# Two adjacency-matmul graph layers, each with residual and layer norm

A Trainium2 kernel in raw Bass, and a series of changes to it. Each change is traced through the code, then its result is given.

Sixteen turns of 512 nodes form the first pass and sixteen more the second. In each turn `sync` streams adjacency tiles into a ring, `act` and the vector engine split each unit into two float32r parts `a1` and `a2`, and the tensor engine accumulates three partial products in PSUM. During the first pass the finished columns `y1` and `y2` already feed second-layer partial sums, which go to the DRAM tensor `partial` and return through `parts_in`. A group's bias, residual and layer norm run beside the matmuls of the turns after it, shared by the vector engine, `act` and `pool`, with twelve of the steps counted on `chain`. Explicit semaphores order the engines, `a1_ready`, `a2_ready` and `units_used` for the units and `chain`, `root_ready`, `norm_ready`, `y1_ready` and `y2_ready` for the norm.

## The reference

~~~python
import numpy as np
import jax
import jax.numpy as jnp
def _softmax(x, axis=-1):
    return jax.nn.softmax(x, axis=axis)
def _gelu(x):
    return jax.nn.gelu(x, approximate=True)
def _silu(x):
    return jax.nn.silu(x)
def _sigmoid(x):
    return jax.nn.sigmoid(x)
def _layernorm(x, axis=-1, eps=1e-05):
    m = jnp.mean(x, axis=axis, keepdims=True)
    v = jnp.var(x, axis=axis, keepdims=True)
    return (x - m) / jnp.sqrt(v + eps)
def _scatter_add(tgt, idx, src, axis=0):
    return tgt.at[idx].add(src)
def _segment_sum(src, seg, n):
    return jax.ops.segment_sum(src, seg, n)
kernel_name = 'mk_adj_resnorm_d2_adj_r2_8fed75'
def setup_inputs(seed: int=0):
    np.random.seed(seed)
    _w = jnp.asarray
    def _rec_inputs():
        import jax
        import jax.numpy as jnp
        _gk = jax.random.key(seed)
        x = -0.0005207 + 1.001 * jax.random.normal(jax.random.fold_in(_gk, 1), (8192, 128), jnp.float32)
        _a = jax.random.bernoulli(jax.random.fold_in(_gk, 2), 0.000976562, (8192, 8192))
        _a = jnp.logical_or(_a, jnp.eye(8192, dtype=bool))
        _af = _a.astype(jnp.float32)
        _af = _af * jax.random.uniform(jax.random.fold_in(_gk, 3), (8192, 8192), jnp.float32, 0.05, 1)
        adj = _af
        return (x, adj)
    x, adj = _rec_inputs()
    def _L0_gnn_setup():
        import jax, jax.numpy as jnp
        import numpy as np
        IN_DIM = 128
        OUT_DIM = 128
        N = 8192
        key = jax.random.key(seed)
        k_x, k_adj, k_w, k_b = jax.random.split(key, 4)
        x = jax.random.normal(k_x, (N, IN_DIM), dtype=jnp.float32)
        adj = jax.random.uniform(k_adj, (N, N), dtype=jnp.float32)
        bound = 1.0 / np.sqrt(2 * IN_DIM)
        W = jax.random.uniform(k_w, (OUT_DIM, 2 * IN_DIM), dtype=jnp.float32, minval=-bound, maxval=bound)
        b = jax.random.uniform(k_b, (OUT_DIM,), dtype=jnp.float32, minval=-bound, maxval=bound)
        return {'x': x, 'adj': adj, 'W': W, 'b': b}
    _L0_gnn_all = _L0_gnn_setup()
    _L0_gnn_in = {k: v for k, v in _L0_gnn_all.items() if k in ('W', 'b')}
    del _L0_gnn_all
    def _L1_gnn_setup():
        import jax, jax.numpy as jnp
        import numpy as np
        ALPHA = 0.1
        N, F = (8192, 128)
        key = jax.random.key(seed)
        k1, k2, k3 = jax.random.split(key, 3)
        x = jax.random.normal(k1, (N, F), dtype=jnp.float32)
        adj = jax.random.uniform(k2, (N, N), dtype=jnp.float32)
        h = jax.random.normal(k3, (N, F), dtype=jnp.float32)
        return {'x': x, 'adj': adj, 'h': h}
    _L1_gnn_all = _L1_gnn_setup()
    _L1_gnn_in = {k: v for k, v in _L1_gnn_all.items() if k in ('h',)}
    del _L1_gnn_all
    return {'x': x, 'adj': adj, 'L0_gnn_W': _L0_gnn_in['W'], 'L0_gnn_b': _L0_gnn_in['b'], 'L1_gnn_h': _L1_gnn_in['h']}
def reference(x, adj, L0_gnn_W, L0_gnn_b, L1_gnn_h):
    import jax
    import jax.numpy as jnp
    def _L0_gnn_ref(x, adj, W, b):
        import jax, jax.numpy as jnp
        import numpy as np
        IN_DIM = 128
        OUT_DIM = 128
        N = 8192
        h_N = jnp.matmul(adj, x)
        h_cat = jnp.concatenate([x, h_N], axis=-1)
        out = jnp.maximum(jnp.einsum('nd,od->no', h_cat, W) + b, 0.0)
        return out
    def _L1_gnn_ref(x, adj, h):
        import jax, jax.numpy as jnp
        import numpy as np
        ALPHA = 0.1
        N, F = (8192, 128)
        return (1.0 - ALPHA) * (adj @ x) + ALPHA * h
    x = _layernorm(x + _L0_gnn_ref(x, adj, L0_gnn_W, L0_gnn_b), axis=-1)
    x = _layernorm(x + _L1_gnn_ref(x, adj, L1_gnn_h), axis=-1)
    return x
_drawn_inputs = setup_inputs
def setup_inputs(seed=0):
    import zlib
    import numpy as np
    out = dict(_drawn_inputs(seed))
    spreads = {}
    factors = {}
    for name, (base, spread) in spreads.items():
        noise = np.random.default_rng([zlib.crc32(name.encode()), seed]).standard_normal(out[name].shape)
        drawn = base * np.exp(spread * noise) if base else spread * noise
        out[name] = jnp.asarray(drawn.astype(out[name].dtype))
    for name, factor in factors.items():
        out[name] = (out[name] * factor).astype(out[name].dtype)
    return out
~~~

## The kernel

This version passes the check below.

~~~python
from contextlib import ExitStack
import concourse.bass as bass
from concourse import mybir
F32 = mybir.dt.float32
F32R = mybir.dt.float32r
ALU = mybir.AluOpType
ACT = mybir.ActivationFunctionType
P = 128
NODES = 8192
FEAT = 128
GROUP = 512
GROUPS = NODES // GROUP
SUPERS = 8
PER_SUPER = GROUPS // SUPERS
LAG = GROUPS // 2
LAG_SUPER = SUPERS // 2
BLOCKS = GROUP // P
TILES = GROUPS
UNIT = 2 * GROUP
RAW_SLOTS = 4
SPLIT_SLOTS = 4
CHUNKS = 4
EPS = 1e-5
ALPHA = 0.1
CHAIN = 12
def second_pass_tiles(sup):
    return list(range((sup + LAG_SUPER if sup < LAG_SUPER else sup) * PER_SUPER, TILES))
class Body:
    def __init__(self, layer, sup, n, prev):
        self.layer, self.sup, self.n, self.prev = layer, sup, n, prev
        first = sup * PER_SUPER
        self.shared, self.extra = [], []
        if layer == 0:
            self.g = n
            own = list(range(first, TILES))
            self.shared = list(range(first))
            if sup < LAG_SUPER:
                self.base = n * (2 * TILES)
                self.stores = n
            else:
                self.extra = list(range(first - LAG, first))
                self.base = n * (2 * TILES + 2 * LAG) + (-LAG * 2 * LAG)
                self.stores = n * 2 + -LAG
        else:
            self.g = n - GROUPS
            own = second_pass_tiles(sup)
            before = PASS1_UNITS + sum(PER_SUPER * 2 * len(second_pass_tiles(s)) for s in range(sup))
            self.base = n * (2 * len(own)) + (before - (GROUPS + first) * 2 * len(own))
        self.tiles = ([("own", j) for j in own[:-2]] + [("shared", j) for j in self.shared[:-2]]
                      + [("extra", j) for j in self.extra] + [("shared", j) for j in self.shared[-2:]]
                      + [("own", j) for j in own[-2:]])
        self.units = 2 * len(self.tiles)
        self.after_extra = self.units - 8
        self.after_shared = self.units - 4
        self.late = layer == 1 and sup > 0
        if layer == 1:
            self.first2 = (self.base - PASS1_UNITS) // 2
    def slot(self, t):
        return t % RAW_SLOTS if self.layer == 0 else RING[(self.first2 + t) % len(RING)]
    def loaded(self, t):
        if self.layer == 0:
            return self.base * (16 // (2 * RAW_SLOTS)) + 16 * (t // RAW_SLOTS + 2)
        rounds = (self.first2 + t) // len(RING) + 1
        if self.slot(t) >= RAW_SLOTS:
            return 16 * rounds
        return 16 * (1 + PASS1_UNITS // (2 * RAW_SLOTS) + rounds)
PASS1_UNITS = GROUPS * 2 * TILES + (GROUPS - LAG) * 2 * LAG
PARTIAL_STORES = GROUPS + (GROUPS - LAG)
UNITS = PASS1_UNITS + sum(PER_SUPER * 2 * len(second_pass_tiles(s)) for s in range(SUPERS))
RING = [4, 5, 6, 7, 8, 9, 0, 1, 10, 2, 3]
DEPTH = 4
def turns(eng, run, last_apart=False):
    for n in range(PER_SUPER):
        run(Body(0, 0, n, 0 if n else None))
    for sup in range(1, SUPERS - 1 if last_apart else SUPERS):
        with eng.Fori(sup * PER_SUPER, (sup + 1) * PER_SUPER) as n:
            run(Body(0, sup, n, 0))
    if last_apart:
        for n in range(GROUPS - PER_SUPER, GROUPS):
            run(Body(0, SUPERS - 1, n, 0))
    for n in range(GROUPS, 2 * GROUPS):
        run(Body(1, (n - GROUPS) // PER_SUPER, n, 1 if n > GROUPS else 0))
def positive(value):
    return not isinstance(value, int) or value > 0
def resnorm_kernel(nc, xp, xt, at, w, bias, ht, out, partial):
    ctx = ExitStack()
    with ctx:
        def sb(name, shape, dt=F32):
            return ctx.enter_context(nc.sbuf_tensor(name, shape, dt))
        def sem(name):
            return ctx.enter_context(nc.semaphore(name))
        y1 = sb("y1", [P, NODES], F32R)
        y2 = sb("y2", [P, NODES], F32R)
        y1f, y2f = (t[:, :].bitcast(F32) for t in (y1, y2))
        raw = sb("raw", [P, RAW_SLOTS, 2 * UNIT])
        a1 = sb("a1", [P, SPLIT_SLOTS, UNIT], F32R)
        a2 = sb("a2", [P, SPLIT_SLOTS, UNIT], F32R)
        a1f = a1[:, :, :].bitcast(F32)
        wt = sb("wt", [P, 2, FEAT])
        biasb = sb("biasb", [P, FEAT])
        side = sb("side", [P, GROUP])
        ident = side[:, :P]
        hT = sb("hT", [P, GROUP])
        sumT = sb("sumT", [P, GROUP])
        part = sb("part", [P, GROUP])
        xs = sb("xs", [P, GROUP])
        res = sb("res", [P, GROUP])
        nrm = sb("nrm", [P, GROUP])
        stats = sb("stats", [P, BLOCKS, 6])
        small = sb("small", [P, 15, BLOCKS])
        (msum, mdif, m2, nmean, within, half, between, var, root, inv, square, term, factor, rstd, shift) = (
            small[:, k, :] for k in range(15))
        with nc.sbuf_tensor("xparts", [P, GROUPS, 2, GROUP], F32R) as xparts:
            pass
        spare = sb("spare", [P, GROUPS // 2, 2 * UNIT])
        parts_in = [spare[:, GROUPS // 2 - 1, k * GROUP:(k + 1) * GROUP] for k in range(DEPTH)]
        xf = xparts[:, :, :, :].bitcast(F32)
        xflat = xf.rearrange("p g h c -> p (g h c)")
        acc = ctx.enter_context(nc.psum_tensor("acc", [P, 2 * GROUP], F32))
        acc2 = ctx.enter_context(nc.psum_tensor("acc2", [P, GROUP], F32))
        acc1 = ctx.enter_context(nc.psum_tensor("acc1", [P, GROUP], F32))
        z = ctx.enter_context(nc.psum_tensor("z", [P, GROUP], F32))
        const_loaded = sem("const_loaded")
        ident_zero = sem("ident_zero")
        ident_ready = sem("ident_ready")
        slot_loaded = [sem(f"slot_loaded{k}") for k in range(len(RING))]
        x1_ready = sem("x1_ready")
        x2_ready = sem("x2_ready")
        a1_ready = sem("a1_ready")
        a2_ready = sem("a2_ready")
        units_used = sem("units_used")
        xt_loaded = sem("xt_loaded")
        h_loaded = sem("h_loaded")
        xs_ready = sem("xs_ready")
        sum0_ready = sem("sum0_ready")
        sum1_ready = sem("sum1_ready")
        z_ready = sem("z_ready")
        chain = sem("chain")
        biased = sem("biased")
        root_ready = sem("root_ready")
        norm_ready = sem("norm_ready")
        y1_ready = sem("y1_ready")
        y2_ready = sem("y2_ready")
        part_ready = sem("part_ready")
        part_stored = sem("part_stored")
        part_loaded = [sem(f"part_loaded{k}") for k in range(DEPTH)]
        mid_loaded = sem("mid_loaded")
        mid_added = sem("mid_added")
        mid_ready = sem("mid_ready")
        out_stored = [sem(f"out_stored{k}") for k in range(DEPTH)]
        last_stored = sem("last_stored")
        block = ctx.enter_context(nc.Block())
        def half_of(slot, half_):
            cols = slice(half_ * UNIT, (half_ + 1) * UNIT)
            return raw[:, slot, cols] if slot < RAW_SLOTS else spare[:, slot - RAW_SLOTS, cols]
        def norm_buffer(n):
            return (res, nrm, hT, part)[n % DEPTH]
        def moment_steps(eng, n):
            def step3():
                eng.wait_ge(chain, n * CHAIN + 2)
                eng.tensor_tensor(msum, stats[:, :, 1], stats[:, :, 4], ALU.add)
                eng.tensor_tensor(mdif, stats[:, :, 1], stats[:, :, 4], ALU.subtract)
                eng.tensor_tensor(m2, stats[:, :, 2], stats[:, :, 5], ALU.add).then_inc(chain, 1)
            def step4():
                eng.wait_ge(chain, n * CHAIN + 3)
                eng.tensor_scalar(nmean, msum, -0.5, None, ALU.mult)
                eng.tensor_scalar(within, m2, 1.0 / FEAT, EPS, ALU.mult, ALU.add)
                eng.tensor_scalar(half, mdif, 0.5, None, ALU.mult).then_inc(chain, 1)
            def step5():
                eng.wait_ge(chain, n * CHAIN + 4)
                eng.tensor_tensor(between, half, half, ALU.mult).then_inc(chain, 1)
            def step6():
                eng.wait_ge(chain, n * CHAIN + 5)
                eng.tensor_tensor(var, within, between, ALU.add).then_inc(chain, 1)
            return [step3, step4, step5, step6]
        def root_steps(eng, n):
            def step8():
                eng.wait_ge(chain, n * CHAIN + 7)
                eng.tensor_tensor(square, inv, inv, ALU.mult).then_inc(chain, 1)
            def step9():
                eng.wait_ge(chain, n * CHAIN + 8)
                eng.tensor_tensor(term, square, var, ALU.mult).then_inc(chain, 1)
            def step10():
                eng.wait_ge(chain, n * CHAIN + 9)
                eng.tensor_scalar(factor, term, -0.5, 1.5, ALU.mult, ALU.add).then_inc(chain, 1)
            def step11():
                eng.wait_ge(chain, n * CHAIN + 10)
                eng.tensor_tensor(rstd, factor, inv, ALU.mult).then_inc(chain, 1)
            def step12():
                eng.wait_ge(chain, n * CHAIN + 11)
                eng.tensor_tensor(shift, nmean, rstd, ALU.mult).then_inc(chain, 1)
            return [step8, step9, step10, step11, step12]
        def chunk(tile, c, part_):
            return tile[:, c * (GROUPS // CHUNKS):(c + 1) * (GROUPS // CHUNKS), part_, :]
        def blocks(tile):
            return tile[:, :].rearrange("p (b f) -> p b f", b=BLOCKS)
        @block.sync
        def _(sp):
            for c in range(CHUNKS):
                sp.dma_start(raw[:, c, :], xp[c]).then_inc(slot_loaded[c], 16)
            ahead = [(g - GROUPS, j) for g in range(GROUPS, 2 * GROUPS)
                     for _, j in Body(1, (g - GROUPS) // PER_SUPER, g, 1).tiles]
            def second_pass_load(i):
                slot = RING[i % len(RING)]
                if i >= len(RING):
                    sp.wait_ge(a2_ready, PASS1_UNITS + 2 * (i - len(RING)) + 2)
                elif slot < RAW_SLOTS:
                    sp.wait_ge(a2_ready, PASS1_UNITS - 2 * (RAW_SLOTS - slot) + 2)
                else:
                    done = last_turn.tiles.index(("shared", 2 * (slot - RAW_SLOTS) + 1))
                    sp.wait_ge(units_used, last_turn.base + 2 * done + 2)
                tile = at[ahead[i][0], ahead[i][1]]
                place = raw[:, slot, :] if slot < RAW_SLOTS else spare[:, slot - RAW_SLOTS, :]
                sp.dma_start(place, tile).then_inc(slot_loaded[slot], 16)
            last_turn = Body(0, SUPERS - 1, GROUPS - 1, 0)
            early = RING.index(0)
            def turn(b):
                if b.layer == 1:
                    for t in range(len(b.tiles)):
                        if b.first2 + t >= early:
                            second_pass_load(b.first2 + t)
                    return
                for t, (kind, j) in enumerate(b.tiles):
                    tile = at[b.n + -LAG, j] if kind == "extra" else at[b.g, j]
                    sp.lower_val(tile.offset * 4)
                    if isinstance(b.n, int) and b.n == 0 and t < RAW_SLOTS:
                        sp.wait_ge(x2_ready, t + 1)
                    else:
                        sp.wait_ge(a2_ready, b.base + (2 * t - 2 * RAW_SLOTS + 2))
                    sp.dma_start(raw[:, b.slot(t), :], tile).then_inc(slot_loaded[b.slot(t)], 16)
                    if isinstance(b.n, int) and b.n == GROUPS - 1 and t >= 7 and t % 2 == 1 and (t - 7) // 2 < early:
                        second_pass_load((t - 7) // 2)
            turns(sp, turn, last_apart=True)
            for n in (2 * GROUPS - 2, 2 * GROUPS - 1):
                sp.wait_ge(norm_ready, n + 1)
                sp.dma_start(out[n - GROUPS], blocks(norm_buffer(n))).then_inc(last_stored, 16)
            sp.wait_ge(last_stored, 2 * 16)
        @block.scalar
        def _(act):
            for c in range(CHUNKS):
                act.wait_ge(slot_loaded[c], 16)
                act.activation(chunk(xparts, c, 0), raw[:, c, :].rearrange("p (g c) -> p g c", g=GROUPS // CHUNKS),
                               ACT.Copy).then_inc(x1_ready, 1)
            def sum0_out(n):
                act.activation(sumT[:, :], acc[:, bass.ds(n % 2 * GROUP, GROUP)], ACT.Copy).then_inc(sum0_ready, 1)
            def root_step(n):
                act.wait_ge(chain, n * CHAIN + 6)
                act.activation(root, var, ACT.Sqrt).then_inc(root_ready, 1)
            def norm_step(n, layer, halves=(0, 1)):
                for half_ in halves:
                    if half_ == 0:
                        act.wait_ge(chain, n * CHAIN + CHAIN)
                        if layer == 0 and positive(n):
                            act.wait_ge(y2_ready, n)
                    before, after = (res, nrm) if layer == 0 else (norm_buffer(n), norm_buffer(n))
                    for k in range(half_ * BLOCKS // 2, (half_ + 1) * BLOCKS // 2):
                        last = act.activation(blocks(after)[:, k, :], blocks(before)[:, k, :], ACT.Identity,
                                              bias=shift[:, k:k + 1], scale=rstd[:, k:k + 1])
                if halves[-1] == 1:
                    last.then_inc(norm_ready, 1)
            def y1_step(n):
                act.wait_ge(norm_ready, n + 1)
                act.activation(y1[:, bass.ds(n * GROUP, GROUP)], nrm[:, :], ACT.Copy).then_inc(y1_ready, 1)
            def turn(b):
                prev = b.n + -1
                for u in range(b.units):
                    if u % 2 == 0:
                        act.wait_ge(slot_loaded[b.slot(u // 2)], b.loaded(u // 2))
                    if not (isinstance(b.n, int) and b.n == 0 and u < SPLIT_SLOTS):
                        act.wait_ge(units_used, b.base + (u - SPLIT_SLOTS + 1))
                    act.activation(a1[:, u % SPLIT_SLOTS, :], half_of(b.slot(u // 2), u % 2),
                                   ACT.Copy).then_inc(a1_ready, 1)
                    if u == 2 and b.prev == 0:
                        act.wait_ge(units_used, b.base)
                        if positive(prev):
                            act.wait_ge(z_ready, prev)
                        sum0_out(prev)
                    if b.shared and not b.extra and u == b.after_shared + 2:
                        act.wait_ge(units_used, b.base + b.after_shared)
                        act.wait_ge(part_stored, b.stores * 16)
                        act.activation(part[:, :], acc1[:, :], ACT.Copy).then_inc(part_ready, 1)
                    if b.prev == 0:
                        if u == (13 if b.layer == 0 else 8):
                            root_step(prev)
                        for half_ in range(2):
                            if u == (18 if b.layer == 0 else 10) + half_:
                                norm_step(prev, 0, halves=(half_,))
                        if u == (20 if b.layer == 0 else 11):
                            y1_step(prev)
                    if b.late:
                        if u == 1:
                            root_step(b.n + -2)
                        for half_ in range(2):
                            if u == min(3 + half_, b.units - 1):
                                norm_step(b.n + -2, 1, halves=(half_,))
            turns(act, turn)
            root_step(2 * GROUPS - 2)
            norm_step(2 * GROUPS - 2, 1)
            root_step(2 * GROUPS - 1)
        @block.vector
        def _(dve):
            for c in range(CHUNKS):
                dve.wait_ge(x1_ready, c + 1)
                dve.tensor_tensor(chunk(xparts, c, 1), raw[:, c, :].rearrange("p (g c) -> p g c", g=GROUPS // CHUNKS),
                                  chunk(xf, c, 0), ALU.subtract).then_inc(x2_ready, 1)
            def sum1_out(n):
                dve.wait_ge(part_loaded[n % DEPTH], (n - GROUPS) // DEPTH * 16 + 16)
                dve.tensor_tensor(sumT[:, :], acc[:, bass.ds(n % 2 * GROUP, GROUP)], parts_in[n % DEPTH],
                                  ALU.add).then_inc(sum1_ready, 1)
            def steps(n, layer, late=False, hurry=False):
                def done(ins):
                    ins.then_inc(chain, 1)
                def bias_step():
                    if positive(n):
                        dve.wait_ge(norm_ready, n)
                    dve.wait_ge(const_loaded, 32)
                    dve.wait_ge(z_ready, n + 1)
                    dve.tensor_tensor(blocks(res), blocks(z), biasb[:, :].unsqueeze(1).broadcast_to([P, BLOCKS, FEAT]),
                                      ALU.add).then_inc(biased, 1)
                def step1():
                    dve.wait_ge(xs_ready, n + 1)
                    if layer == 0:
                        dve.wait_ge(biased, n + 1)
                        done(dve.scalar_tensor_tensor(res[:, :], res[:, :], 0.0, xs[:, :], ALU.max, ALU.add))
                    else:
                        dve.wait_ge(chain, n * CHAIN)
                        if n - GROUPS < DEPTH:
                            dve.wait_ge(y2_ready, GROUPS)
                            dve.wait_ge(part_stored, PARTIAL_STORES * 16)
                        else:
                            dve.wait_ge(out_stored[n % DEPTH], (n - GROUPS) // DEPTH * 16)
                        dve.wait_ge(z_ready, n + 1)
                        done(dve.scalar_tensor_tensor(norm_buffer(n)[:, :], z[:, :], 1.0 - ALPHA, xs[:, :], ALU.mult, ALU.add))
                def step2():
                    dve.wait_ge(chain, n * CHAIN + 1)
                    source = res if layer == 0 else norm_buffer(n)
                    for k in range(BLOCKS):
                        last = dve.bn_stats(stats[:, k, :], blocks(source)[:, k, :])
                    done(last)
                def split_step():
                    dve.wait_ge(y1_ready, n + 1)
                    at_n = bass.ds(n * GROUP, GROUP)
                    dve.tensor_tensor(y2[:, at_n], nrm[:, :], y1f[:, at_n], ALU.subtract).then_inc(y2_ready, 1)
                def step7():
                    dve.wait_ge(root_ready, n + 1)
                    done(dve.reciprocal(inv, root))
                if hurry:
                    return ([(4, bias_step), (5, step1), (6, step2)] + list(zip((7, 7, 7, 7), moment_steps(dve, n)))
                            + [(9, step7)] + list(zip((9, 9, 9, 9, 9), root_steps(dve, n))) + [(12, split_step)])
                if layer == 0:
                    return ([(7, bias_step), (8, step1), (9, step2)] + list(zip((10, 11, 11, 12), moment_steps(dve, n)))
                            + [(14, step7)] + list(zip((15, 15, 16, 16, 17), root_steps(dve, n))) + [(21, split_step)])
                return [(1, step7)] if late else [(3, step1), (4, step2)]
            def turn(b):
                prev = b.n + -1
                todo = steps(prev, b.prev, hurry=b.layer == 1 and b.prev == 0) if b.prev is not None else []
                if b.late:
                    todo = steps(b.n + -2, 1, late=True) + todo
                for u in range(b.units):
                    dve.wait_ge(a1_ready, b.base + (u + 1))
                    dve.tensor_tensor(a2[:, u % SPLIT_SLOTS, :],
                                      half_of(b.slot(u // 2), u % 2),
                                      a1f[:, u % SPLIT_SLOTS, :], ALU.subtract).then_inc(a2_ready, 1)
                    for when, step in todo:
                        if min(when, b.units - 1) == u:
                            step()
                    if u == 1 and b.prev == 1:
                        dve.wait_ge(units_used, b.base)
                        dve.wait_ge(z_ready, prev)
                        sum1_out(prev)
                    if b.extra and u == b.after_extra + 1:
                        dve.wait_ge(units_used, b.base + b.after_extra)
                        dve.wait_ge(mid_loaded, (b.n - LAG) * 16 + 16)
                        dve.tensor_tensor(part[:, :], acc2[:, :], part[:, :], ALU.add).then_inc(mid_added, 1)
                    if b.extra and u == b.after_extra + 2:
                        dve.wait_ge(mid_added, b.n - (LAG - 1))
                        dve.wait_ge(h_loaded, b.n * 32 + (16 - LAG * 32))
                        dve.scalar_tensor_tensor(part[:, :], hT[:, :], ALPHA / (1.0 - ALPHA), part[:, :],
                                                 ALU.mult, ALU.add).then_inc(mid_ready, 1)
                    if b.extra and u == b.after_shared + 2:
                        dve.wait_ge(units_used, b.base + b.after_shared)
                        dve.wait_ge(h_loaded, b.n * 32 + (32 - LAG * 32))
                        dve.wait_ge(part_stored, b.stores * 16 + 16)
                        dve.scalar_tensor_tensor(part[:, :], hT[:, :], ALPHA / (1.0 - ALPHA), acc1[:, :],
                                                 ALU.mult, ALU.add).then_inc(part_ready, 1)
            turns(dve, turn)
            dve.wait_ge(units_used, UNITS)
            dve.wait_ge(z_ready, 2 * GROUPS - 1)
            sum1_out(2 * GROUPS - 1)
            n = 2 * GROUPS - 1
            for _, step in steps(n - 1, 1, late=True):
                step()
            for step in root_steps(dve, n - 1):
                step()
            for _, step in steps(n, 1):
                step()
            for step in moment_steps(dve, n):
                step()
            for _, step in steps(n, 1, late=True):
                step()
            for step in root_steps(dve, n):
                step()
            dve.wait_ge(chain, n * CHAIN + CHAIN)
            for k in range(BLOCKS):
                rows = blocks(norm_buffer(n))[:, k, :]
                last = dve.tensor_scalar(rows, rows, rstd[:, k:k + 1], shift[:, k:k + 1], ALU.mult, ALU.add)
            last.then_inc(norm_ready, 1)
        @block.tensor
        def _(pe):
            def x_parts(step):
                cols = slice(step % BLOCKS * FEAT, (step % BLOCKS + 1) * FEAT)
                return xparts[:, step // BLOCKS, 0, cols], xparts[:, step // BLOCKS, 1, cols]
            def y_parts(step):
                cols = slice(step * FEAT, (step + 1) * FEAT)
                return y1[:, cols], y2[:, cols]
            def three(dst, parts, slot, half_, first, last):
                w1, w2 = parts
                cols = slice(half_ * GROUP, (half_ + 1) * GROUP)
                pe.matmul(dst, w1, a1[:, slot, cols], start=first, stop=False)
                pe.matmul(dst, w2, a1[:, slot, cols], start=False, stop=False)
                return pe.matmul(dst, w1, a2[:, slot, cols], start=False, stop=last)
            def epilogue(n, layer):
                if layer == 0:
                    pe.wait_ge(const_loaded, 32)
                    pe.wait_ge(xt_loaded, n * 16 + 16)
                    pe.wait_ge(sum0_ready, n + 1)
                    for k in range(BLOCKS):
                        rows = slice(k * P, (k + 1) * P)
                        pe.matmul(z[:, rows], side[:, rows], wt[:, 0, :], start=True, stop=False)
                        last = pe.matmul(z[:, rows], sumT[:, rows], wt[:, 1, :], start=False, stop=True)
                else:
                    pe.wait_ge(ident_ready, 1)
                    pe.wait_ge(sum1_ready, n - (GROUPS - 1))
                    for k in range(BLOCKS):
                        rows = slice(k * P, (k + 1) * P)
                        last = pe.transpose(z[:, rows], sumT[:, rows], ident)
                last.then_inc(z_ready, 1)
            def turn(b):
                own = acc[:, bass.ds(b.n % 2 * GROUP, GROUP)]
                for t, (kind, j) in enumerate(b.tiles):
                    if isinstance(b.n, int) and b.n == 0 and j % (TILES // CHUNKS) == 0:
                        pe.wait_ge(x2_ready, j // (TILES // CHUNKS) + 1)
                    if kind == "shared" and j == b.shared[0]:
                        pe.wait_ge(y2_ready, b.shared[-1])
                        pe.wait_ge(part_ready, b.n - 1)
                    if kind == "shared" and j == b.shared[-1]:
                        pe.wait_ge(y2_ready, len(b.shared))
                    if b.layer == 1 and isinstance(b.n, int):
                        if t == 0:
                            pe.wait_ge(y2_ready, GROUPS - 1)
                        if j == GROUPS - 1:
                            pe.wait_ge(y2_ready, GROUPS)
                    for half_ in range(2):
                        u = 2 * t + half_
                        slot = u % SPLIT_SLOTS
                        pe.wait_ge(a2_ready, b.base + (u + 1))
                        for s in range(2):
                            step = j * BLOCKS + 2 * half_ + s
                            sub = (half_, s)
                            if kind == "extra":
                                last = three(acc2[:, :], y_parts(step), slot, s,
                                             (j, sub) == (b.extra[0], (0, 0)), (j, sub) == (b.extra[-1], (1, 1)))
                                continue
                            last = three(own, x_parts(step) if b.layer == 0 else y_parts(step), slot, s,
                                         (t, sub) == (0, (0, 0)), (t, sub) == (len(b.tiles) - 1, (1, 1)))
                            if kind == "shared":
                                last = three(acc1[:, :], y_parts(step), slot, s,
                                             (j, sub) == (b.shared[0], (0, 0)), (j, sub) == (b.shared[-1], (1, 1)))
                        last.then_inc(units_used, 1)
                    if b.prev == 1 - t:
                        epilogue(b.n + -1, b.prev)
            turns(pe, turn)
            pe.wait_ge(chain, (2 * GROUPS - 2) * CHAIN + 1)
            epilogue(2 * GROUPS - 1, 1)
        @block.gpsimd
        def _(pool):
            pool.dma_start(wt[:, :, :], w).then_inc(const_loaded, 16)
            pool.dma_start(biasb[:, :], bias).then_inc(const_loaded, 16)
            pool.memset(part[:, :], 0.0).then_inc(part_ready, 1)
            pool.wait_ge(part_ready, 1)
            for g in range(PER_SUPER):
                pool.dma_start(partial[g], part[:, :]).then_inc(part_stored, 16)
            pool.wait_ge(x2_ready, CHUNKS)
            def turn(b):
                first = isinstance(b.n, int) and b.n == 0
                at_g = bass.ds(b.g * GROUP, GROUP)
                if b.layer == 0:
                    if not first:
                        pool.wait_ge(z_ready, b.n)
                    pool.dma_start(side[:, :], xt[:, at_g]).then_inc(xt_loaded, 16)
                    if b.extra:
                        pool.dma_start(hT[:, :], ht[:, bass.ds(b.n * GROUP + -LAG * GROUP, GROUP)]).then_inc(h_loaded, 16)
                        pool.wait_ge(part_stored, b.stores * 16)
                        pool.dma_start(part[:, :], partial[b.n + -LAG]).then_inc(mid_loaded, 16)
                        pool.wait_ge(mid_ready, b.n - (LAG - 1))
                    if not first:
                        pool.wait_ge(chain, b.n * CHAIN + (1 - CHAIN))
                    pool.tensor_tensor(xs[:, :], xflat[:, bass.ds(b.g * (2 * GROUP), GROUP)],
                                       xflat[:, bass.ds(b.g * (2 * GROUP) + GROUP, GROUP)], ALU.add).then_inc(xs_ready, 1)
                    if b.extra:
                        pool.dma_start(partial[b.n + -LAG], part[:, :]).then_inc(part_stored, 16)
                        pool.dma_start(hT[:, :], ht[:, at_g]).then_inc(h_loaded, 16)
                    if b.shared:
                        pool.wait_ge(part_ready, b.n)
                        pool.dma_start(partial[b.g], part[:, :]).then_inc(part_stored, 16)
                else:
                    if b.late:
                        for step in root_steps(pool, b.n - 2):
                            step()
                    if isinstance(b.n, int) and b.n == GROUPS:
                        pool.wait_ge(z_ready, GROUPS)
                        pool.memset(ident, 0.0).then_inc(ident_zero, 1)
                        pool.wait_ge(ident_zero, 1)
                        pool.affine_select(out=ident, in_=ident, compare_op=ALU.not_equal, fill=1.0,
                                           base=0, pattern=[[-1, P]], channel_multiplier=1).then_inc(ident_ready, 1)
                        pool.wait_ge(part_stored, PARTIAL_STORES * 16)
                        pool.wait_ge(units_used, PASS1_UNITS)
                        for n in range(GROUPS, GROUPS + DEPTH - 1):
                            load_part(n)
                    else:
                        pool.wait_ge(sum1_ready, b.n - GROUPS)
                    if b.n + DEPTH - 1 < 2 * GROUPS:
                        load_part(b.n + DEPTH - 1)
                    if b.prev == 1:
                        for step in moment_steps(pool, b.n - 1):
                            step()
                    pool.wait_ge(chain, b.n * CHAIN + (1 - CHAIN))
                    if isinstance(b.n, int) and b.n == GROUPS:
                        pool.wait_ge(y2_ready, GROUPS)
                    pool.tensor_tensor(xs[:, :], y1f[:, at_g], y2f[:, at_g], ALU.add).then_inc(xs_ready, 1)
                    if b.late:
                        store(b.n - 2)
            def load_part(n):
                pool.dma_start(parts_in[n % DEPTH], partial[n - GROUPS]).then_inc(part_loaded[n % DEPTH], 16)
            def store(n):
                pool.wait_ge(norm_ready, n + 1)
                pool.dma_start(out[n - GROUPS], blocks(norm_buffer(n))).then_inc(out_stored[n % DEPTH], 16)
            turns(pool, turn)
            for n in range(2 * GROUPS - DEPTH, 2 * GROUPS):
                pool.wait_ge(out_stored[n % DEPTH], (GROUPS // DEPTH - (n >= 2 * GROUPS - 2)) * 16)
def kernel(x, adj, L0_gnn_W, L0_gnn_b, L1_gnn_h):
    import numpy as np
    import concourse.bacc as bacc
    from concourse.bass_utils import run_bass_kernel_spmd
    x, adj, w, b, h = (np.asarray(a) for a in (x, adj, L0_gnn_W, L0_gnn_b, L1_gnn_h))
    c = np.ascontiguousarray
    arrays = {
        "xp": c(x.reshape(CHUNKS, -1, P, FEAT).transpose(0, 2, 1, 3)).reshape(CHUNKS, P, -1),
        "xt": c(x.T),
        "ht": c(h.T),
        "at": c(adj.reshape(GROUPS, GROUP, TILES, BLOCKS, P).transpose(0, 2, 4, 3, 1)).reshape(
            GROUPS, TILES, P, BLOCKS * GROUP),
        "w": c(w.reshape(FEAT, 2, FEAT).transpose(2, 1, 0)),
        "bias": c(np.broadcast_to(b, (P, FEAT))),
    }
    nc = bacc.Bacc("TRN2", target_bir_lowering=False, num_devices=1)
    ins = {k: nc.dram_tensor(k, a.shape, mybir.dt.from_np(a.dtype), kind="ExternalInput").ap()
           for k, a in arrays.items()}
    out = nc.dram_tensor("out", (NODES, FEAT), F32, kind="ExternalOutput").ap()
    partial = nc.dram_tensor("partial", (GROUPS, P, GROUP), F32).ap()
    resnorm_kernel(nc, ins["xp"], ins["xt"], ins["at"], ins["w"], ins["bias"], ins["ht"],
                   out.rearrange("(g b p) f -> g p b f", g=GROUPS, b=BLOCKS), partial)
    r = run_bass_kernel_spmd(nc, [arrays], core_ids=[0])
    return r.results[0]["out"]
~~~

## The check

Each version is built for the chip and then run in the instruction-level simulator with its race detector on. The run must end, and the outputs must be finite and agree with the reference within bounds. A version can fail by a data race (a PSUM bank conflict among them), a semaphore race, a deadlock, NaN or inf, wrong values, a read of memory that it has not written, or a refusal by the build. The simulator fills memory that was never written with NaN and refuses most reads of bytes that still belong to an earlier tile.

## Change 1, to the kernel above

~~~diff
--- before.py
+++ after.py
@@ -345,8 +345,7 @@
                     dve.wait_ge(root_ready, n + 1)
                     done(dve.reciprocal(inv, root))
                 if hurry:
-                    return ([(4, bias_step), (5, step1), (6, step2)] + list(zip((7, 7, 7, 7), moment_steps(dve, n)))
-                            + [(9, step7)] + list(zip((9, 9, 9, 9, 9), root_steps(dve, n))) + [(12, split_step)])
+                    return [(4, bias_step), (5, step1), (6, step2), (9, step7), (12, split_step)]
                 if layer == 0:
                     return ([(7, bias_step), (8, step1), (9, step2)] + list(zip((10, 11, 11, 12), moment_steps(dve, n)))
                             + [(14, step7)] + list(zip((15, 15, 16, 16, 17), root_steps(dve, n))) + [(21, split_step)])
@@ -508,21 +507,25 @@
                         for step in root_steps(pool, b.n - 2):
                             step()
                     if isinstance(b.n, int) and b.n == GROUPS:
-                        pool.wait_ge(z_ready, GROUPS)
-                        pool.memset(ident, 0.0).then_inc(ident_zero, 1)
-                        pool.wait_ge(ident_zero, 1)
-                        pool.affine_select(out=ident, in_=ident, compare_op=ALU.not_equal, fill=1.0,
-                                           base=0, pattern=[[-1, P]], channel_multiplier=1).then_inc(ident_ready, 1)
                         pool.wait_ge(part_stored, PARTIAL_STORES * 16)
                         pool.wait_ge(units_used, PASS1_UNITS)
+                        pool.wait_ge(xs_ready, GROUPS)
                         for n in range(GROUPS, GROUPS + DEPTH - 1):
                             load_part(n)
                     else:
                         pool.wait_ge(sum1_ready, b.n - GROUPS)
                     if b.n + DEPTH - 1 < 2 * GROUPS:
                         load_part(b.n + DEPTH - 1)
-                    if b.prev == 1:
-                        for step in moment_steps(pool, b.n - 1):
+                    if b.n == GROUPS:
+                        pool.wait_ge(z_ready, GROUPS)
+                        pool.memset(ident, 0.0).then_inc(ident_zero, 1)
+                        pool.wait_ge(ident_zero, 1)
+                        pool.affine_select(out=ident, in_=ident, compare_op=ALU.not_equal, fill=1.0,
+                                           base=0, pattern=[[-1, P]], channel_multiplier=1).then_inc(ident_ready, 1)
+                    for step in moment_steps(pool, b.n - 1):
+                        step()
+                    if b.n == GROUPS:
+                        for step in root_steps(pool, b.n - 1):
                             step()
                     pool.wait_ge(chain, b.n * CHAIN + (1 - CHAIN))
                     if isinstance(b.n, int) and b.n == GROUPS:
~~~

The moment and root steps of group `GROUPS - 1` move from the vector engine to `pool`, and `ident` is now built after the first `load_part` calls, behind an added `xs_ready` wait. Two things are to be checked: whether `chain` and `root_ready` still let every step of that group run once and in order, and whether `load_part` writes `parts_in` only after the last reads of `xparts`.

Group 15 starts with `chain` at 15 * 12 = 180. The short `hurry` list keeps `step1` at unit 5 and `step2` at unit 6, giving 182. In turn 16 `moment_steps(pool, b.n - 1)` awaits 182 to 185 and leaves 186, which `act` awaits at unit 8 before raising `root_ready` to 16. `step7` at unit 9 makes 187, and `root_steps(pool, b.n - 1)` makes 192, awaited by `norm_step` at unit 10. Turn 17 takes the moments of group 16, and the late roots begin at `b.n - 2` = 16, so group 15 gets each step once, in order.

`xparts` is released before `spare` is allocated, and both take 64 KiB per partition. `parts_in` is the last slot of `spare`, over groups 14 and 15 of `xparts`. Their last readers are the first-pass matmuls and the `xs` additions in `pool`. `units_used` at `PASS1_UNITS` = 640 covers every such matmul; `xs_ready` at 16 covers one addition per turn, group 15's included. Both waits precede the first `load_part`, so its writes follow every read.

Verdict: it passes the check.

Result: the version passed the check.

## Change 2, on top of change 1

~~~diff
--- before.py
+++ after.py
@@ -386,24 +386,9 @@
             dve.wait_ge(units_used, UNITS)
             dve.wait_ge(z_ready, 2 * GROUPS - 1)
             sum1_out(2 * GROUPS - 1)
-            n = 2 * GROUPS - 1
-            for _, step in steps(n - 1, 1, late=True):
-                step()
-            for step in root_steps(dve, n - 1):
-                step()
-            for _, step in steps(n, 1):
-                step()
-            for step in moment_steps(dve, n):
-                step()
-            for _, step in steps(n, 1, late=True):
-                step()
-            for step in root_steps(dve, n):
-                step()
-            dve.wait_ge(chain, n * CHAIN + CHAIN)
-            for k in range(BLOCKS):
-                rows = blocks(norm_buffer(n))[:, k, :]
-                last = dve.tensor_scalar(rows, rows, rstd[:, k:k + 1], shift[:, k:k + 1], ALU.mult, ALU.add)
-            last.then_inc(norm_ready, 1)
+            for n, late in ((2 * GROUPS - 2, True), (2 * GROUPS - 1, False), (2 * GROUPS - 1, True)):
+                for _, step in steps(n, 1, late):
+                    step()
         @block.tensor
         def _(pe):
             def x_parts(step):
~~~

The vector engine's tail is cut to `step7` of the second-last group and `step1`, `step2` and `step7` of the last. Two things are to be checked: whether some engine still runs `root_steps` for both groups and `moment_steps` for the last, so that `chain` reaches every awaited value, and whether the last group's `norm_buffer` is still normalized and `norm_ready` raised to `2 * GROUPS`.

Group 30 owns `chain` values 361 to 372. Turn 31 runs its `step1` and `step2` on the vector engine and its `moment_steps` on `pool`, leaving 366; `act` runs `root_step(2 * GROUPS - 2)` and the new loop's first pass runs `step7`, leaving 367. `pool` calls `root_steps` under `if b.late` for groups 16 to 29 and under `if b.n == GROUPS` for group 15; the vector engine's ordinary list serves groups 0 to 14. The five increments of group 30 from 368 to 372 lost their issuer.

The second pass enters `step1` of group 31, whose `dve.wait_ge(chain, n * CHAIN)` needs 372. The three increments left, from `step1`, `step2` and `step7`, sit behind that wait on the same engine. `act` waits for 372 in `norm_step(2 * GROUPS - 2, 1)`, so `norm_ready` stays at 30 while `sync` needs 31.

The deleted `tensor_scalar` loop was also what normalized group 31 and raised `norm_ready` to 32. That second fault lies beyond the `chain` wait, which stops every path to it: a deadlock.

Verdict: it deadlocks.

Result: the version deadlocked.

~~~text
DeadlockException: Deadlock detected!
simulate(): machine quiescent with 10 timeline(s) still parked — deadlock:
  Core 0: DVE waits for an instruction of its own.
  The program has branches, so an instruction said to be still to come may never run.
  Core 0: DVE is stuck at I-6390 (EventSemaphore, just before kernel.py:333): chain (Sem125) is 367 and must be >= 372. DVE I-6391 (TensorScalarPtr, kernel.py:333) would add 1, but comes 1 instruction after this wait, on the same engine; 2 more instructions would add to it.
  Core 0: ACT is stuck at I-3789 (Activation, kernel.py:257): chain (Sem125) is 367 and must be >= 372. DVE I-6391 (TensorScalarPtr, kernel.py:333) would add 1, but comes 1 instruction after I-6390, where DVE is stuck; 2 more instructions would add to it.
[cut]
~~~

## Change 3, on top of change 1

~~~diff
--- before.py
+++ after.py
@@ -231,10 +231,6 @@
                     if isinstance(b.n, int) and b.n == GROUPS - 1 and t >= 7 and t % 2 == 1 and (t - 7) // 2 < early:
                         second_pass_load((t - 7) // 2)
             turns(sp, turn, last_apart=True)
-            for n in (2 * GROUPS - 2, 2 * GROUPS - 1):
-                sp.wait_ge(norm_ready, n + 1)
-                sp.dma_start(out[n - GROUPS], blocks(norm_buffer(n))).then_inc(last_stored, 16)
-            sp.wait_ge(last_stored, 2 * 16)
         @block.scalar
         def _(act):
             for c in range(CHUNKS):
~~~

The sync engine's stores of the last two groups, with their `norm_ready` and `last_stored` waits, are removed. Two things are to be checked: whether every block of `out`, groups `2 * GROUPS - 2` and `2 * GROUPS - 1` included, is still written by some engine, and whether the final `out_stored` waits in `pool` match the number of stores made on each semaphore.

The deleted loop issued `sp.dma_start(out[n - GROUPS], ...)` for `n` of 30 and 31, which are `out[14]` and `out[15]`. The other stores are `store(b.n - 2)` in `pool`, issued under `if b.late`. A body is late when `layer == 1 and sup > 0`, so for `n` from 18 to 31, and the stored groups are 16 to 29: `out[0]` to `out[13]`. Groups 30 and 31 are still normalized in `hT` and `part`, and `norm_ready` still reaches 32, but those buffers stay in SBUF.

On the semaphores, groups 16, 20, 24, 28 and 17, 21, 25, 29 give four stores to each of `out_stored[0]` and `out_stored[1]`. The other two get three each, from 18, 22, 26 and 19, 23, 27. The final loop awaits 64, 64, 48 and 48, which these counts meet, so the run ends normally.

What decides is the first place. Each block of `out` holds 512 rows, so the last 1024 rows are never written and the output there is the simulator's NaN.

Verdict: it produces NaN or inf.

Result: the version produced NaN or inf.

~~~text
output 0 (8192, 128): relative error nan (under 2e-2 is asked for); farthest at (7168, 0): nan for 0.2509765625; 131072 of 1048576 elements are not finite
~~~

## Change 4, to the kernel above

~~~diff
--- before.py
+++ after.py
@@ -345,11 +345,11 @@
                     dve.wait_ge(root_ready, n + 1)
                     done(dve.reciprocal(inv, root))
                 if hurry:
-                    return ([(4, bias_step), (5, step1), (6, step2)] + list(zip((7, 7, 7, 7), moment_steps(dve, n)))
-                            + [(9, step7)] + list(zip((9, 9, 9, 9, 9), root_steps(dve, n))) + [(12, split_step)])
+                    return ([(4, bias_step), (5, step1), (5, step2)] + list(zip((6, 6, 6, 6), moment_steps(dve, n)))
+                            + [(8, step7)] + list(zip((8, 8, 9, 9, 9), root_steps(dve, n))) + [(11, split_step)])
                 if layer == 0:
-                    return ([(7, bias_step), (8, step1), (9, step2)] + list(zip((10, 11, 11, 12), moment_steps(dve, n)))
-                            + [(14, step7)] + list(zip((15, 15, 16, 16, 17), root_steps(dve, n))) + [(21, split_step)])
+                    return ([(7, bias_step), (8, step1), (9, step2)] + list(zip((10, 11, 12, 12), moment_steps(dve, n)))
+                            + [(14, step7)] + list(zip((15, 15, 16, 17, 18), root_steps(dve, n))) + [(21, split_step)])
                 return [(1, step7)] if late else [(3, step1), (4, step2)]
             def turn(b):
                 prev = b.n + -1
~~~

Several vector-engine steps of first-layer groups move to other units, in both the `hurry` list and the ordinary list, while `act` keeps its units. Two things are to be checked: whether no step that waits on `root_ready` or `y1_ready` blocks a unit that `act` needs before raising it, and whether `chain` reaches the values awaited by `root_step` and `norm_step` from units already fed by `a1_ready`.

In turn 16 `step7` now stands at unit 8, where `act` writes `a1` for unit 8 and then runs `root_step(prev)`. That call awaits 186 on `chain`, reached at vector unit 6 by the four moment steps, so `root_ready` rises without anything from vector unit 8. `split_step` at unit 11 waits on `y1_ready`, which `act` raises in its own unit 11 after filling `a1` for that unit. Its norm needs `chain` at 192, from vector unit 9, and `act` can fill unit 11 once the tensor engine is done through unit 7. Neither wait closes a circle.

In ordinary turns `step5` moves to unit 12, where `step6` already stands, ahead of `root_step` at unit 13, and `step7` stays at 14. `step12` is now at unit 18, the unit in which `act` begins `norm_step`. The `a1` activation of unit 18 precedes that call, so the vector engine has `a1_ready` for unit 18 and raises `chain` to the awaited value. `y1_step` at 20 and `split_step` at 21 keep their order. The waits inside each step are unchanged.

Verdict: it passes the check.

Result: the version passed the check.
